# A change to a kernel

A Trainium2 kernel in raw Bass. Each change is traced through the code before it is run; then its result is given, and at the end why.

## The inputs

From the reference program:

~~~python
kernel_name = 'mk_flamingo_gated_d1_seqx_r4_7e499d'
~~~

The reference program's inputs, by name, type and shape:

~~~text
x: float32 [16, 128, 512]
ctx_2048: float32 [16, 128, 512]
g_xattn: float32 [1]
g_ffn: float32 [1]
L0_xattn_gamma: float32 []
L0_ffn_down_w: float32 [512, 256]
L0_ffn_down_b: float32 [256]
L0_ffn_up_w: float32 [256, 512]
L0_ffn_up_b: float32 [512]
L0_ffn_router_w: float32 [512, 8]
L0_ffn_router_b: float32 [8]
L0_ffn_shared_w1: float32 [256, 256]
L0_ffn_shared_b1: float32 [256]
L0_ffn_shared_w2: float32 [256, 256]
L0_ffn_shared_b2: float32 [256]
L0_ffn_core_w: float32 [512, 512]
L0_ffn_core_b: float32 [512]
L0_ffn_e0_w1: float32 [256, 256]
L0_ffn_e0_b1: float32 [256]
L0_ffn_e0_w2: float32 [256, 256]
L0_ffn_e0_b2: float32 [256]
L0_ffn_e1_w1: float32 [256, 512]
L0_ffn_e1_b1: float32 [512]
L0_ffn_e1_w2: float32 [512, 256]
L0_ffn_e1_b2: float32 [256]
L0_ffn_e2_w1: float32 [256, 768]
L0_ffn_e2_b1: float32 [768]
L0_ffn_e2_w2: float32 [768, 256]
L0_ffn_e2_b2: float32 [256]
L0_ffn_e3_w1: float32 [256, 1024]
L0_ffn_e3_b1: float32 [1024]
L0_ffn_e3_w2: float32 [1024, 256]
L0_ffn_e3_b2: float32 [256]
L0_ffn_e4_w1: float32 [256, 256]
L0_ffn_e4_b1: float32 [256]
L0_ffn_e4_w2: float32 [256, 256]
L0_ffn_e4_b2: float32 [256]
L0_ffn_e5_w1: float32 [256, 512]
L0_ffn_e5_b1: float32 [512]
L0_ffn_e5_w2: float32 [512, 256]
L0_ffn_e5_b2: float32 [256]
L0_ffn_e6_w1: float32 [256, 768]
L0_ffn_e6_b1: float32 [768]
L0_ffn_e6_w2: float32 [768, 256]
L0_ffn_e6_b2: float32 [256]
L0_ffn_e7_w1: float32 [256, 1024]
L0_ffn_e7_b1: float32 [1024]
L0_ffn_e7_w2: float32 [1024, 256]
L0_ffn_e7_b2: float32 [256]
~~~

## The kernel

This version passes the check below. Parts that the changes do not touch are left out, as marked.

~~~python
from contextlib import ExitStack
import numpy as np
import concourse.bass as bass
from concourse import mybir
F32 = mybir.dt.float32
F16 = mybir.dt.float16
U32 = mybir.dt.uint32
I32 = mybir.dt.int32
ALU = mybir.AluOpType
ACT = mybir.ActivationFunctionType
AX = mybir.AxisListType
P = 128
B, D, L = 16, 128, 512
NH, DH = 8, 16
QUADS = NH // 2
LB = L // P
SCALE = DH ** -0.5
EPS = 1e-5
HID = [256, 512, 768, 1024, 256, 512, 768, 1024]
E = len(HID)
LAT = 256
NT = sum(HID) // P
# ... lines 23 to 35 left out
K_ID, K_M1, K_M2, K_ME, K_MO, K_PH, K_IOTA, K_COST, K_E = 0, 128, 256, 384, 385, 386, 388, 396, 428
NCONST = 460
G4 = 4
NG = B // G4
BLK = 256
# ... lines 41 to 49 left out
    def __init__(self, sem, step=1):
        self.sem, self.step, self.value, self.at = sem, step, 0, {}
    def plan(self, *key, n=1):
        self.value += self.step * n
        self.at[key] = self.value
class Clock:
    def __init__(self, eng, period, setup, apart=False):
        self.eng, self.turn, self.period, self.setup = eng, None, period, setup
        self.apart = apart
    def wait(self, tally, *key, apart=False):
        if key not in tally.at:
            assert self.turn is None and key[0] < 0
            return
        v = tally.at[key]
        if self.turn is not None:
            later = (key[0] + self.period,) + key[1:]
            v = v + self.turn * (tally.at[later] - v)
            if apart or self.apart:
                v = self.eng.to_reg(v)
                self.eng.wait_ge(self.setup.sem, self.setup.value)
        self.eng.wait_ge(tally.sem, v)
    def index(self, n):
        return n if self.turn is None else n + self.turn * self.period
# ... lines 73 to 79 left out
    rest = [kt(g(n)).reshape(P, -1) for n in ("down_w", "core_w", "up_w")]
    wall = np.ascontiguousarray(np.concatenate(w1 + w2 + rest, 1))
    col = lambda n: f(g(n)).reshape(-1, P).T
    bcol = np.ascontiguousarray(np.concatenate(
        [col(n + "b1") for n in experts] + [col("down_b")] + half_columns([col(f"e{e}_b1") for e in range(E)]), 1))
    b2 = np.zeros((P, LAT), np.float32)
    for e in range(E):
        b2[e] = f(g(f"e{e}_b2"))
    b2[E] = f(g("shared_b2"))
    rw = np.zeros((P, LB, 32), np.float32)
# ... lines 90 to 101 left out
def constants():
# ... lines 103 to 120 left out
    packed = [e + 8 * (HALVES[e] - 1) + 16 * HBASE[e] + 256 * FIRST[e] for e in range(E)]
# ... lines 122 to 128 stand in the diff
    with ExitStack() as whole:
        ps = lambda n, s, c: c.enter_context(nc.psum_tensor(n, s, F32))
        sb = lambda n, s, d=F32, c=whole: c.enter_context(nc.sbuf_tensor(n, s, d))
        sem = lambda n: whole.enter_context(nc.semaphore(n))
        keep = {
            "cst": sb("cst", [P, NCONST]), "whi": sb("whi", [P, NCOL], F16), "wlo": sb("wlo", [P, NCOL], F16),
            "gate": sb("gate", [P, 6]),
# ... lines 136 to 144 stand in the diff
                    tail, rest = parts_b[name](eng)
                    parts_a[name](eng, tail)
# ... lines 147 to 149 left out
            block.tensor(both("tensor"))
# ... lines 151 to 157 stand in the diff
    X, XA, u = keep["X"], keep["XA"], keep["u"]
    xt = [X[:, i, :] for i in range(2)]
    ct = [X[:, 2 + i, :] for i in range(2)]
    wst = [v[:, :, :].rearrange("p t q -> p (t q)")[:, 0:WCH] for v in (XA, u)]
    stacks = lambda i: [A(f"{n}{i}", [P, 2, QUADS, L], F16) for n in ("QS", "KS")] + [A(f"VT{i}", [P, LB, 2, QUADS, 32])]
# ... lines 163 to 165 left out
    qf, stats = A("qf", [P, L]), A("stats", [P, 6])
    pair.append(stacks(1))
    QS, KS, VT = zip(*pair)
# ... lines 169 to 171 left out
    mv = [A(f"mv{i}", [P, 2]) for i in range(2)]
# ... lines 173 to 175 left out
    cme = A("cme", [P, 2])
# ... lines 177 to 182 stand in the diff
    T = lambda n, step=1: Tally(sem(n), step)
    t_cst, t_gates, t_one, t_vt, t_gate = T("a_cst", 16), T("a_gates", 16), T("a_ones", 16), T("a_vt"), T("a_gate")
    t_set = [T(f"a_set{i}") for i in range(2)]
    t_x, t_c, t_wl = ([T(f"{n}_in{i}", 16) for i in range(2)] for n in ("x", "ctx", "w"))
    t_sq, t_sk = T("q_out", 16), T("k_out", 16)
# ... lines 188 to 194 stand in the diff
    t_max, t_dve, t_pool = T("dve_max"), T("dve_small"), T("pool")
    t_cst.plan("all")
    STEPS, BEHIND = 8, 8
    def pe_jobs(w):
        jobs = []
# ... lines 200 to 229 left out
                t_ring.plan(*k); t_use.plan(*k)
# ... lines 231 to 250 stand in the diff
            t_pool.plan(*k)
# ... lines 252 to 256 left out
        if 0 <= w < B:
            t_wl[w % 2].plan(w)
# ... lines 259 to 269 stand in the diff
            body(ck, w)
        with eng.Fori(0, (B - 6) // 2) as turn:
# ... lines 272 to 274 left out
        ck.turn = None
# ... lines 276 to 281 stand in the diff
            ck.wait(stored, b)
            ck.wait(t_ring, b - 2, "st", 4 * g + 3, 3)
# ... lines 284 to 291 left out
        def load_x(ck, b):
            ck.wait(t_pool, b - 2, "qf")
            sp.dma_start(xt[b % 2], x[ck.index(b)]).then_inc(t_x[b % 2].sem, 16)
        def load_ctx(ck, b):
            ck.wait(t_pool, b - 2, "kl")
            ck.wait(t_ring, b - 2, "vt", 1)
            sp.dma_start(ct[b % 2], ctx_kv[ck.index(b)]).then_inc(t_c[b % 2].sem, 16)
        def load_weights(ck, n):
# ... lines 300 to 306 stand in the diff
                load_ctx(ck, 0)
                for dst, src in ((gate[:, 0:1], gx.partition_broadcast(P)),
                                 (gate[:, 1:2], gf.partition_broadcast(P)), (gate[:, 2:3], gamma.partition_broadcast(P))):
                    sp.dma_start(dst, src).then_inc(t_gates.sem, 16)
# ... lines 311 to 328 left out
            if b < B:
                for side in ((0, 1) if w < 0 else (1, 0)):
                    scr, parts, t_, last = ((sq, qhl, t_sq, "ql"), (sk, khl, t_sk, "kl"))[side]
                    ck.wait(t_pool, b, last)
                    sp.dma_start(scr[ck.index(b)].rearrange("t p q -> p t q"), parts[b % 2][:, :, :]).then_inc(t_.sem, 16)
# ... lines 334 to 353 stand in the diff
        def ring_free(ck, key):
# ... lines 355 to 413 left out
    def scalar(act, tail):
# ... lines 415 to 421 left out
        def body(ck, w):
# ... lines 423 to 425 left out
            for kind, b, *rest in pe_jobs(w):
# ... lines 427 to 448 left out
                if kind == "st":
# ... lines 450 to 453 left out
                    if row:
                        max_row(ck, *row)
                        row = None
                elif kind == "m":
# ... lines 458 to 463 left out
                    row = b, g
# ... lines 465 to 470 left out
            if row:
                max_row(ck, *row)
# ... lines 473 to 478 stand in the diff
                ck.wait(t_x[b % 2], b)
                dve.bn_stats(stats[:, :], xt[i]).then_inc(t_dve.sem, 1)
# ... lines 481 to 486 stand in the diff
                dve.reciprocal(rc[:, :], dc[:, :]).then_inc(t_dve.sem, 1)
        def body(ck, w):
            todo = dve_small(w)
# ... lines 490 to 493 left out
            if 0 <= w < B:
# ... lines 495 to 507 stand in the diff
            pool.memset(VT[i][:, :, :, :, :], 1.0).then_inc(t_vt.sem, 1)
        pool.wait_ge(t_cst.sem, 16)
        def job(ck, b, what):
            i = b % 2
            done = lambda ins: ins.then_inc(t_pool.sem, 1)
# ... lines 513 to 520 left out
            elif what == "num":
                ck.wait(t_pool, b, "nb")
                done(pool.tensor_tensor(tn[:, :], tn[:, :], ao[i][:, :], ALU.add))
            elif what == "att":
# ... lines 525 to 530 stand in the diff
            elif what == "veps":
                done(pool.tensor_scalar(v[:, 1:2], m[:, 1:2], EPS, None, ALU.add))
# ... lines 533 to 559 left out
        def body(ck, w):
# ... lines 561 to 563 left out
            if w < 0:
                pool.wait_ge(t_gate.sem, 1)
                pool.tensor_tensor(gate[:, 5:6], gate[:, 3:4], gate[:, 2:3], ALU.mult).then_inc(t_gate.sem, 1)
# ... lines 567 to 572 stand in the diff
    def free_early(eng):
        eng.wait_ge(t_ring.sem, t_ring.at[B - 2, "st", 7, 3])
        eng.wait_ge(t_pv.sem, t_pv.at[B - 2, 7])
        eng.wait_ge(t_sq.sem, t_sq.value)
        eng.wait_ge(t_sk.sem, t_sk.value)
    def free_products(eng):
        eng.wait_ge(t_pv.sem, t_pv.value)
        eng.wait_ge(t_use.sem, t_use.value)
        eng.wait_ge(t_ev.sem, t_ev.value)
# ... lines 582 to 597 stand in the diff
    X, XA, u = keep["X"], keep["XA"], keep["u"]
    gsc = nc.dram_tensor("g_rows", [DUMP + BLK, 2 * LAT], F16, kind="Internal").ap()
    ysc = nc.dram_tensor("y_rows", [NJ * BLK, LAT], F32, kind="Internal").ap()
    xbs = nc.dram_tensor("xb_rows", [B, P, L], F32, kind="Internal").ap()
    uh, ul = A("uh", [P, LB, L], F16), A("ul", [P, LB, L], F16)
# ... lines 603 to 611 stand in the diff
    red = A("red", [P, 8, G4])
# ... lines 613 to 618 left out
    rk, pk, slf = A("rk", [P, G4, E]), A("pk", [P, 2, G4, E]), A("slf", [P, NG, 2, G4])
# ... lines 620 to 628 left out
    ti = tmp[1].bitcast(I32)[:, NJ * E:NJ * (E + 6)].rearrange("p (n j) -> p n j", n=6)
# ... lines 630 to 641 stand in the diff
    ah, al = ([uv[:, (2 * k + i) * 1024:(2 * k + i + 1) * 1024].rearrange("p (n q) -> p n q", n=4) for i in range(2)] for k in range(2))
    af = [flat(X)[:, i * 1024:(i + 1) * 1024].rearrange("p (n q) -> p n q", n=4) for i in range(2)]
# ... lines 644 to 646 left out
    Y = [ps(f"Y{i}", [P, G4, LAT], c) for i in range(2)]
    EH = [ps(f"EH{i}", [P, 2, L], c) for i in range(2)]
    H = [EH[i // 2][:, i % 2, :] for i in range(4)]
# ... lines 650 to 656 stand in the diff
    t_pe, t_act, t_dve, t_pool = T("f_pe"), T("f_act"), T("f_dve"), T("f_pool")
    t_sc = [T(f"scatter_out{i}", 16) for i in range(2)]
# ... lines 659 to 664 left out
    R_ = lambda names: [("r", n) for n in names]
    route_a = ["psum", "prcp", "pp"] + [f"max{t}" for t in range(G4)] + [f"idx{t}" for t in range(G4)] + \
              ["tif", "m1", "m2", "ms", "dz", "cs", "ca"]
    route_b = ["rk", "p1", "p2", "sl", "su"]
    route_c = ["e1", "g1", "g2", "G1", "G2", "G"]
    tables = ["nf", "nz", "ni", "nb", "H", "c1", "c2", "c3", "ex", "dx", "A", "M1", "r1", "M2", "r2", "pki", "D", "valid",
# ... lines 671 to 714 stand in the diff
    bank = lambda *o: H[place[o] % 4]
# ... lines 716 to 733 left out
    for what in PLACES:
# ... lines 735 to 764 left out
    t_z, t_zd, t_zp = T("f_z"), T("f_zd"), T("f_zp")
    def wait(eng, tally, *key):
        if key in tally.at:
# ... lines 768 to 788 stand in the diff
                             (lp[:, :], coreb.partition_broadcast(P)),
                             (rbb[:, :, :], rb.unsqueeze(0).broadcast_to([G4, E]).partition_broadcast(P))):
                sp.dma_start(dst, src).then_inc(t_in.sem, 16)
        def rest():
# ... lines 793 to 807 stand in the diff
            sp.wait_ge(t_zd.sem, 9)
# ... lines 809 to 812 left out
            wait(sp, t_dve, NG - 1, "r", "ro")
# ... lines 814 to 821 stand in the diff
                    wait(sp, t_pe, "E", j - 4, "h", 1)
                sp.dma_start_transpose(gT[j % 4], gsc[bass.ds(at, BLK), :]).then_inc(t_gt[j % 4].sem, 16)
            for j in range(3):
                load(j)
            sp.wait_ge(t_xs.sem, t_xs.value)
# ... lines 827 to 846 left out
    def tensor(pe):
        def three(dst, wc, mh, ml, first, last, swap=False, skip=False):
# ... lines 849 to 852 left out
        def bias_products(lo, hi):
            for n in range(lo, hi, 4):
                for k, (g_, w_, q) in enumerate((g_, w_, q) for g_, w_ in ((gbh, whi), (gbl, whi), (gbh, wlo)) for q in range(4)):
                    wc = slice(C_W2 + (n + q) * LAT, C_W2 + (n + q + 1) * LAT)
                    m = pe.matmul(Y[0][32 * q:32 * q + 32, 0, :], g_[:, n + q, :], w_[:, wc],
                                  start=(n == 0 and k < 4), stop=(n == NT - 4 and k >= 8))
            return m
        def bank_free(o):
            n = place[o] - 4
            if n >= 0:
# ... lines 863 to 871 left out
                else:
                    wait(pe, t_act, q, name, i)
        def do(r, name, i):
            if (r, name, i) in place:
                bank_free((r, name, i))
# ... lines 877 to 886 stand in the diff
                    m = pe.matmul(dst[32 * k:32 * k + 32, :], rws[:, k, :], uf[:, k, :], start=True, stop=True)
            elif name == "lt":
                wait(pe, t_act, r, "lg", 0)
# ... lines 890 to 898 left out
            elif name == "a":
                if i == 0:
                    for k in range(2):
                        wait(pe, t_pool, r, "gh", k)
                        wait(pe, t_dve, r, "gl", k)
                for k in range(2):
                    c0 = C_W1 + (FIRST[E] + i) * LAT + k * P
                    m = three(dst, slice(c0, c0 + P), gh[:, k, :], gl[:, k, :], k == 0, k == 1)
# ... lines 907 to 914 stand in the diff
# ... lines 915 to 954 left out
        def hidden(j, v):
            wait(pe, t_gt[j % 4], j)
            g = gT[j % 4]
            for n in range(2):
# ... lines 959 to 964 left out
                for s in range(2):
                    tile = 2 * n + s
                    dst = EH[j % 2][:, n, s * BLK:(s + 1) * BLK]
# ... lines 968 to 971 left out
        def output(j, v):
# ... lines 973 to 987 left out
            m.then_inc(t_pe.sem, 1)
# ... lines 989 to 1011 stand in the diff
            at = {}
# ... lines 1013 to 1047 left out
    def scalar(act):
# ... lines 1049 to 1094 left out
        def before_17():
            ends["early"](act)
            act.wait_ge(t_in.sem, t_in.value)
            act.activation(gb[:, :], bc[:, 0:NT], ACT.Gelu).then_inc(t_z.sem, 1)
        def columns(j):
            v = act.value_load(bo[0:1, j:j + 1], min_val=0, max_val=8 * (sum(HALVES) - 1))
            if j >= 2:
# ... lines 1102 to 1123 stand in the diff
            columns(0)
            for j in range(NJ):
                for n in range(2):
                    wait(act, t_pe, "E", j, "h", n)
# ... lines 1128 to 1145 left out
    def vector(dve):
# ... lines 1147 to 1152 left out
        def route(r, what):
# ... lines 1154 to 1164 left out
            if what == "lsub":
# ... lines 1166 to 1172 stand in the diff
                return dve.reciprocal(R(2), R(1))
# ... lines 1174 to 1203 left out
                return dve.tensor_tensor(rk[:, :, :], bank(r, "rk", 0)[:, 0:G4 * E].rearrange("p (t e) -> p t e", e=E),
                                         k2(K2_BASE).unsqueeze(1).broadcast_to([P, G4, E]), ALU.add)
# ... lines 1206 to 1237 left out
                return dve.tensor_copy(nf[:, :], bank(r, "tot", 0)[:, 0:E])
# ... lines 1239 to 1336 left out
        def do(r, name, i):
            if name == "ul":
                wait(dve, t_act, r, "uT", i)
                wait(dve, t_act, r, "uh", i)
                wait(dve, t_pe, r - 1, "h", 1)
                m = dve.tensor_tensor(ul[:, i, :], uf[:, i, :], uh[:, i, :], ALU.subtract)
            elif name == "gl":
                wait(dve, t_act, r, "h", i)
                wait(dve, t_pool, r, "gh", i)
                m = dve.tensor_tensor(gl[:, i, :], gf_[:, i, :], gh[:, i, :], ALU.subtract)
            elif name == "gul":
                wait(dve, t_act, r, "guh", i)
                m = dve.tensor_tensor(gul[:, i, :], uf[:, i, :], guh[:, i, :], ALU.subtract)
            elif name == "sal":
# ... lines 1351 to 1362 stand in the diff
                m = dve.scalar_tensor_tensor(out=xb[r % 2][:, i, :], in0=bank(r, "core", i), scalar=gate[:, 4:5],
                                             in1=xb[r % 2][:, i, :], op0=ALU.mult, op1=ALU.add)
            elif name == "r":
                m = route(r, i)
# ... lines 1367 to 1374 stand in the diff
            dve.tensor_tensor(rbb[:, :, :], rbb[:, :, :], cst[:, K_COST:K_COST + G4 * E].rearrange("p (t e) -> p t e", t=G4),
                              ALU.subtract).then_inc(t_zd.sem, 1)
        def before_17():
            dve.wait_ge(t_zd.sem, 3)
            dve.wait_ge(t_z.sem, 1)
# ... lines 1380 to 1388 left out
        def rest():
            ends["products"](dve)
            dve.memset(Gp[:, :, :], 0.0).then_inc(t_zd.sem, 1)
            dve.wait_ge(t_zd.sem, 4)
            dve.memset(Gp[:, :, E:E + 1], 1.0).then_inc(t_zd.sem, 1)
            dve.tensor_copy(ident16, ident).then_inc(t_zd.sem, 1)
# ... lines 1395 to 1412 stand in the diff
            for j in range(NJ + 1):
# ... lines 1414 to 1504 left out
    def gpsimd(pool):
        cast = lambda dst, src, by=1.0: pool.tensor_scalar(dst, src, by, 1.0, ALU.mult, ALU.mult)
        base = cst[:, K_E:K_E + G4 * E]
        def do(r, name, i):
            if name == "sc":
                wait(pool, t_act, r, "row", i)
                wait(pool, t_dve, r, "r", "su")
                for k in range(2):
                    pool.indirect_dma_start(out=gsc[:, :], out_offset=bass.IndirectOffsetOnAxis(ap=slots[:, r, k, i:i + 1], axis=0),
                                            in_=rows[i % 2][:, :], in_offset=None).then_inc(t_sc[i % 2].sem, 16)
                return
            if name == "gh":
                wait(pool, t_act, r, "h", i)
                wait(pool, t_pe, r - 1, "rt", G4 - 1)
                m = cast(gh[:, i, :], gf_[:, i, :])
            elif name == "sah":
                wait(pool, t_act, r, "a", i)
                wait(pool, t_pe, r - 1, "y", i)
# ... lines 1523 to 1566 stand in the diff
                    wait(pool, t_act, "E", j, n)
                    if j >= 2:
                        wait(pool, t_pe, "E", j - 2, "y")
# ... lines 1570 to 1573 left out
            for g in range(NG):
                for i, t in enumerate(C_GROUPS[g]):
                    if g >= 1:
                        wait(pool, t_dve, "C", g - 1, "y2", i)
                    for k in range(2):
# ... lines 1579 to 1590 stand in the diff
    from concourse.bass_utils import run_bass_kernel_spmd
    nc = bacc.Bacc("TRN2", target_bir_lowering=False, num_devices=1)
    wall, bcol, b2, rw = pack(inputs)
# ... lines 1594 to 1606 left out
~~~

## The check

Each version is built for the chip and then run in the instruction-level simulator with its race detector on. The run must end, and the outputs must be finite and agree with the reference within bounds. A version can fail by a data race, a semaphore race, a deadlock, NaN or inf, wrong values, a read of memory that it has not written, or a refusal by the build. The simulator fills memory that was never written with NaN and refuses most reads of bytes that still belong to an earlier tile.

## Change 1, to the kernel above

~~~diff
--- before.py
+++ after.py
@@ -122,7 +122,8 @@
     d[:, K2_PACK:K2_PACK + E] = np.diff([0] + packed)
     return c
 def program(nc, x, ctx_kv, gx, gf, gamma, wall, bcol, b2, rw, rb, upb, coreb, const, ones, out):
-    att = nc.dram_tensor("att_scratch", [B, P, L], F32, kind="Internal").ap()
+    x1s = nc.dram_tensor("x1_rows", [B, P, L], F32, kind="Internal").ap()
+    us = nc.dram_tensor("u_rows", [B, P, L], F32, kind="Internal").ap()
     sq = nc.dram_tensor("q_scratch", [B, 2, P, L], F16, kind="Internal").ap()
     sk = nc.dram_tensor("k_scratch", [B, 2, P, L], F16, kind="Internal").ap()
     sd = nc.dram_tensor("den_scratch", [B, 2, NH, L], F32, kind="Internal").ap()
@@ -136,9 +137,9 @@
             "X": sb("X", [P, G4, L]), "XA": sb("XA", [P, G4, L]), "u": sb("u", [P, G4, L]),
         }
         with ExitStack() as c:
-            parts_a, ends = attention(nc, c, keep, sb, ps, sem, x, ctx_kv, gx, gf, gamma, wall, const, ones, att, sq, sk, sd)
+            parts_a, ends = attention(nc, c, keep, sb, ps, sem, x, ctx_kv, gx, gf, gamma, wall, const, ones, x1s, us, sq, sk, sd)
         with ExitStack() as c:
-            parts_b = ffn(nc, c, keep, sb, ps, sem, ends, x, att, bcol, b2, rw, rb, upb, coreb, const, out)
+            parts_b = ffn(nc, c, keep, sb, ps, sem, ends, x1s, us, bcol, b2, rw, rb, upb, coreb, const, out)
             block = c.enter_context(nc.Block())
             def both(name):
                 def run(eng):
@@ -151,7 +152,7 @@
             block.scalar(both("scalar"))
             block.vector(both("vector"))
             block.gpsimd(both("gpsimd"))
-def attention(nc, c, keep, sb, ps, sem, x, ctx_kv, gx, gf, gamma, wall, const, ones, att, sq, sk, sd):
+def attention(nc, c, keep, sb, ps, sem, x, ctx_kv, gx, gf, gamma, wall, const, ones, x1s, us, sq, sk, sd):
     cst, whi, wlo, gate = keep["cst"], keep["whi"], keep["wlo"], keep["gate"]
     ident = cst[:, K_ID:K_ID + P]
     A = lambda n, s, d=F32: sb(n, s, d, c)
@@ -177,6 +178,7 @@
     dc, rc = A("dc", [P, NH * L // P]), A("rc", [P, NH * L // P])
     rd = A("rd", [P, L])
     ao = [A(f"ao{i}", [P, L]) for i in range(2)]
+    xr, statx, mvx, lnx = A("xr", [P, L]), A("statx", [P, 6]), A("mvx", [P, 2]), A("lnx", [P, 4])
     nat = [ps(f"nat{i}", [P, 2, L], c) for i in range(2)]
     ring = [ps(f"ring{i}", [P, L], c) for i in range(3)]
     pv = ps("pv", [P, L], c)
@@ -188,7 +190,7 @@
     t_stk = [T(f"stack_in{g}", 16) for g in range(2)]
     t_m = [T(f"max_row_in{g}", 16) for g in range(2)]
     t_ds, t_dc, t_rs, t_rb = T("den_out", 16), T("den_in", 16), T("recip_out", 16), T("recip_in", 16)
-    t_st = T("att_out", 16)
+    t_st, t_xr, t_us = T("x1_out", 16), T("x_again", 16), T("u_out", 16)
     t_nat, t_ring, t_pv = T("pe_nat"), T("pe_ring"), T("pe_pv")
     t_use, t_ev = T("act_ring"), T("act_evac")
     t_wh = T("act_whi")
@@ -231,20 +233,23 @@
     place = {k: n for n, k in enumerate(ring_keys)}
     def dve_small(w):
         return ([(w + 1, "stats"), (w + 1, "aggr")] if w + 1 < B else []) + \
-               ([(w - 2, "recip")] if w >= 2 else [])
+               ([(w - 3, "xstats"), (w - 3, "xaggr")] if w >= 3 else []) + \
+               ([(w - 2, "recip")] if 2 <= w < B + 2 else [])
     def pool_jobs(w):
         jobs = []
         if w + 1 < B:
             keys, queries = ("kh", "kl"), ("negm", "veps", "rstd", "rs", "qf", "qh", "ql")
             jobs += [(w + 1, n) for n in (queries + keys if w < 0 else keys + queries)]
-        if w >= 2:
+        if w >= 3:
+            jobs += [(w - 3, n) for n in ("xnegm", "xveps", "xrstd", "u")]
+        if 2 <= w < B + 2:
             jobs += [(w - 2, n) for n in ("na", "nb", "num")]
         if 0 <= w < B:
             jobs += [(w, "wlo")]
-        if w >= 2:
-            jobs += [(w - 2, "att")]
+        if 2 <= w < B + 2:
+            jobs += [(w - 2, "att"), (w - 2, "x1")]
         return jobs
-    for w in range(-1, B + 2):
+    for w in range(-1, B + 3):
         for k in dve_small(w):
             t_dve.plan(*k)
         for k in pool_jobs(w):
@@ -259,11 +264,13 @@
             t_wh.plan(w)
             for g in range(2):
                 t_m[g].plan(w)
-        if w >= 2:
+        if 2 <= w < B + 2:
             t_ds.plan(w - 2, n=2)
             t_rb.plan(w - 2)
-            for t_ in (t_dc, t_rs, t_st):
+            for t_ in (t_dc, t_rs, t_st, t_xr):
                 t_.plan(w - 2)
+        if w >= 3:
+            t_us.plan(w - 3)
     def over_windows(eng, body, tail, apart=False):
         ck = Clock(eng, 2, t_cst, apart)
         for w in range(-1, 4):
@@ -276,6 +283,7 @@
         for w in range(B - 2, B + 2):
             tail.get(w, lambda: None)()
             body(ck, w)
+    late = {}
     def sync(sp, tail):
         def stack(ck, b, g, side):
             scr, dst, parts, stored = ((sq, QS[b % 2], (0, 1, 0), t_sq), (sk, KS[b % 2], (0, 0, 1), t_sk))[side]
@@ -300,7 +308,7 @@
             ck.wait(t_pool, n - 2, "wlo")
             sp.dma_start(wst[n % 2], wall[:, bass.ds(ck.index(n) * WCH, WCH)]).then_inc(t_wl[n % 2].sem, 16)
         def body(ck, w):
-            b, t = w + 1, w - 2
+            b, t, s = w + 1, w - 2, w - 3
             if w < 0:
                 load_x(ck, 0)
                 sp.dma_start(cst[:, :], const[:, 0:NCONST]).then_inc(t_cst.sem, 16)
@@ -334,20 +342,29 @@
                 stack(ck, b, 0, 0 if w < 0 else 1)
                 stack(ck, b, 0, 1 if w < 0 else 0)
             tail.get((w, "loads"), lambda: None)()
+            if s >= 0:
+                ck.wait(t_pool, s, "u")
+                sp.dma_start(us[ck.index(s)], xr[:, :]).then_inc(t_us.sem, 16)
             if t >= 0:
                 ck.wait(t_dve, t, "recip")
                 sp.dma_start(sd[ck.index(t), 1].rearrange("h (s q) -> (h s) q", s=P // NH), rc[:, :]).then_inc(t_rs.sem, 16)
+                ck.wait(t_us, t - 1)
+                sp.dma_start(xr[:, :], x[ck.index(t)]).then_inc(t_xr.sem, 16)
                 ck.wait(t_rs, t)
                 ck.wait(t_pool, t - 1, "att")
                 sp.dma_start(rd[:, :], sd[ck.index(t), 1].unsqueeze(1).broadcast_to([NH, DH, L])).then_inc(t_rb.sem, 16)
-                ck.wait(t_pool, t, "att")
-                sp.dma_start(att[ck.index(t)], ao[t % 2][:, :]).then_inc(t_st.sem, 16)
+                ck.wait(t_pool, t, "x1")
+                sp.dma_start(x1s[ck.index(t)], ao[t % 2][:, :]).then_inc(t_st.sem, 16)
             if b < B:
                 stack(ck, b, 1, 1)
                 stack(ck, b, 1, 0)
             if w < 0:
                 row_of_ones(0)
                 row_of_ones(1)
+        def last_u():
+            sp.wait_ge(t_pool.sem, t_pool.at[B - 1, "u"])
+            sp.dma_start(us[B - 1], xr[:, :]).then_inc(t_us.sem, 16)
+        late["sync"] = last_u
         over_windows(sp, body, tail, apart=True)
     def tensor(pe, tail):
         pe.wait_ge(t_cst.sem, 16)
@@ -473,6 +490,7 @@
         over_windows(act, body, tail)
     def vector(dve, tail):
         dve.memset(KS[0][:, :, :, :], 0.0).then_inc(t_set[0].sem, 1)
+        PLACED = {1: ("stats",), 2: ("aggr",), 5: ("xstats",), 6: ("xaggr",), 9: ("recip",)}
         def small(ck, b, what):
             i = b % 2
             if what == "stats":
@@ -481,6 +499,13 @@
             elif what == "aggr":
                 ck.wait(t_dve, b, "stats", apart=True)
                 dve.bn_aggr(mv[i][:, :], stats[:, :]).then_inc(t_dve.sem, 1)
+            elif what == "xstats":
+                ck.wait(t_pool, b, "x1")
+                dve.bn_stats(statx[:, :], ao[i][:, :]).then_inc(t_dve.sem, 1)
+            elif what == "xaggr":
+                ck.wait(t_dve, b, "xstats", apart=True)
+                ck.wait(t_pool, b - 1, "xveps", apart=True)
+                dve.bn_aggr(mvx[:, :], statx[:, :]).then_inc(t_dve.sem, 1)
             else:
                 ck.wait(t_dc, b)
                 ck.wait(t_rs, b - 1)
@@ -495,13 +520,17 @@
                 for k in range(16):
                     ck.wait(t_nat, w, k)
                     dve.tensor_reduce(mx[:, 2 * k:2 * k + 2], nat[k % 2][:, :, :], AX.X, ALU.max).then_inc(t_max.sem, 1)
-                    if todo and (k in (1, 2) and todo[0][1] != "recip" or k == 9):
+                    if todo and (todo[0][1] in PLACED.get(k, ())):
                         small(ck, *todo.pop(0))
             for job in todo:
                 small(ck, *job)
             if w < 0:
                 dve.memset(KS[1][:, :, :, :], 0.0).then_inc(t_set[1].sem, 1)
                 dve.memset(QS[1][:, :, :, :], 0.0).then_inc(t_set[1].sem, 1)
+        def last_stats():
+            for what in ("xstats", "xaggr"):
+                small(Clock(dve, 2, t_cst), B - 1, what)
+        late["vector"] = last_stats
         over_windows(dve, body, tail)
     def gpsimd(pool, tail):
         for i in range(2):
@@ -525,6 +554,21 @@
                 ck.wait(t_rb, b)
                 ck.wait(t_pool, b, "num")
                 done(pool.tensor_tensor(ao[i][:, :], tn[:, :], rd[:, :], ALU.mult))
+            elif what == "x1":
+                ck.wait(t_xr, b)
+                ck.wait(t_pool, b, "att")
+                done(pool.tensor_tensor(ao[i][:, :], ao[i][:, :], xr[:, :], ALU.add))
+            elif what == "xnegm":
+                ck.wait(t_dve, b, "xaggr")
+                done(pool.tensor_scalar(lnx[:, 0:1], mvx[:, 0:1], -1.0, None, ALU.mult))
+            elif what == "xveps":
+                done(pool.tensor_scalar(lnx[:, 1:2], mvx[:, 1:2], EPS, None, ALU.add))
+            elif what == "xrstd":
+                ck.wait(t_pool, b, "xveps")
+                done(pool.tensor_tensor(lnx[:, 2:3], lnx[:, 1:2], cst[:, K_PH:K_PH + 1], ALU.pow))
+            elif what == "u":
+                ck.wait(t_pool, b, "xrstd")
+                done(pool.tensor_scalar(xr[:, :], ao[i][:, :], lnx[:, 0:1], lnx[:, 2:3], ALU.add, ALU.mult))
             elif what == "negm":
                 ck.wait(t_dve, b, "aggr")
                 done(pool.tensor_scalar(v[:, 0:1], m[:, 0:1], -1.0, None, ALU.mult))
@@ -567,6 +611,10 @@
                 pool.wait_ge(t_gate.sem, 2)
                 pool.tensor_scalar(cme[:, 0:2], cst[:, K_ME:K_ME + 2], gate[:, 5:6], None, ALU.mult).then_inc(t_gate.sem, 1)
                 pool.wait_ge(t_gate.sem, 3)
+        def last_norm():
+            for what in ("xnegm", "xveps", "xrstd", "u"):
+                job(Clock(pool, 2, t_cst), B - 1, what)
+        late["gpsimd"] = last_norm
         over_windows(pool, body, tail, apart=True)
     def free_stacks(eng):
         eng.wait_ge(t_ring.sem, t_ring.at[B - 2, "st", 7, 3])
@@ -582,16 +630,19 @@
     def free_hosts(eng):
         eng.wait_ge(t_pool.sem, t_pool.at[B - 2, "wlo"])
         eng.wait_ge(t_ring.sem, t_ring.at[B - 1, "vt", 1])
+    def free_weights(eng):
+        eng.wait_ge(t_pool.sem, t_pool.at[B - 1, "wlo"])
     def free_all(eng):
         eng.wait_ge(t_st.sem, t_st.value)
     def stored(eng, b):
         eng.wait_ge(t_st.sem, t_st.at[b,])
+        eng.wait_ge(t_us.sem, t_us.at[b,])
     def scores_read(eng):
         eng.wait_ge(t_max.sem, t_max.value)
     return ({"sync": sync, "tensor": tensor, "scalar": scalar, "vector": vector, "gpsimd": gpsimd},
-            {"stacks": free_stacks, "early": free_early, "products": free_products, "hosts": free_hosts, "all": free_all,
-             "stored": stored, "scores": scores_read})
-def ffn(nc, c, keep, sb, ps, sem, ends, x, att, bcol, b2, rw, rb, upb, coreb, const, out):
+            {"stacks": free_stacks, "early": free_early, "products": free_products, "hosts": free_hosts, "weights": free_weights, "all": free_all,
+             "stored": stored, "scores": scores_read, "late": late})
+def ffn(nc, c, keep, sb, ps, sem, ends, x1s, us, bcol, b2, rw, rb, upb, coreb, const, out):
     cst, whi, wlo, gate = keep["cst"], keep["whi"], keep["wlo"], keep["gate"]
     ident = cst[:, K_ID:K_ID + P]
     A = lambda n, s, d=F32: sb(n, s, d, c)
@@ -603,9 +654,8 @@
     bc, b2s, rws = A("bc", [P, NTS + 2]), A("b2s", [P, LAT]), A("rws", [P, LB, 32])
     rbb, tb, lp = A("rbb", [P, G4, E]), A("tb", [P, L]), A("lp", [P, L])
     gb, zs, Z = A("gb", [P, NT]), A("zs", [P, LAT]), A("Z", [P, LAT])
-    st, mv, lnv = A("st4", [P, G4, 6]), A("mv4", [P, G4, 2]), A("ln4", [P, 2, G4])
     uf = A("uf", [P, LB, L])
-    gbs = XA[:, :, :].rearrange("p t q -> p (t q)").bitcast(F16)
+    gbs = u[:, :, :].rearrange("p t q -> p (t q)").bitcast(F16)
     gbh, gbl = (gbs[:, k * NT * 32:(k + 1) * NT * 32].rearrange("p (n c) -> p n c", c=32) for k in range(2))
     gf_, gh, gl = A("gf", [P, 2, L]), A("gh", [P, 2, L], F16), A("gl", [P, 2, L], F16)
     lg, pe_, pp, t8, t8i = A("lg", [P, G4, E]), A("pexp", [P, G4, E]), A("pp", [P, G4, E]), A("top", [P, G4, 8]), A("topi", [P, G4, 8], U32)
@@ -630,12 +680,12 @@
     sah = [b2s[:, :].bitcast(F16), A("sah1", [P, L], F16)[:, :]]
     sal = [A(f"sal{i}", [P, L], F16)[:, :] for i in range(2)]
     rows = [A(f"rows{i}", [P, 2 * LAT], F16) for i in range(2)]
-    acc = A("acc", [P, B, LAT])
     guh, gul = A("guh", [P, LB, L], F16), A("gul", [P, LB, L], F16)
     XB = A("XB", [P, G4, L])
     ysb = [A(f"ysb{i}", [P, 2, LAT]) for i in range(2)]
+    acc = A("acc", [P, B, LAT])
     sa = [y[:, :, :].rearrange("p a c -> p (a c)") for y in ysb]
-    xb = [X, XB]
+    xb, ub = [X, XB], [XA, u]
     flat = lambda v: v[:, :, :].rearrange("p a c -> p (a c)")
     gT = [flat(XA).bitcast(F16)[:, i * 1024:(i + 1) * 1024].rearrange("p (k q) -> p k q", k=4) for i in range(4)]
     uv = flat(u).bitcast(F16)
@@ -650,7 +700,7 @@
     RT = [Y[1][:, 2 * i:2 * i + 2, :].rearrange("p t q -> p (t q)").bitcast(F16) for i in range(2)]
     EY = [Y[1][:, 2 * i:2 * i + 2, :] for i in range(2)]
     T = lambda n, step=1: Tally(sem(n), step)
-    t_in, t_xx, t_xs = T("f_in", 16), T("f_x", 16), T("f_xb_out", 16)
+    t_in, t_xx, t_uu, t_xs = T("f_in", 16), T("f_x", 16), T("f_u", 16), T("f_xb_out", 16)
     t_in.plan("all", n=6)
     t_in2 = T("f_in2", 16)
     t_in2.plan("all", n=2)
@@ -671,44 +721,36 @@
               "e", "h", "t", "f", "b", "sub", "ro0", "ro1", "ro2", "ro", "wo0", "wo", "bo0", "bo", "flag"]
     four = lambda name: [(name, k) for k in range(4)]
     def seq(engine, r):
-        cur = lambda ops: [(r, *o) for o in ops if r >= 0]
-        nxt = lambda ops: [(r + 1, *o) for o in ops if r + 1 < NG]
+        cur = lambda ops: [(r, *o) for o in ops if r < NG]
+        old = lambda ops: [(r - 1, *o) for o in ops if r > 0]
         if engine == "pe":
-            return cur([("a", 0), ("a", 1), ("core", 0), ("rt", 0), ("rt", 1), ("rk", 0)]) + \
-                (cur([("tot", 0)]) if r == NG - 1 else []) + \
-                cur([("core", 1)]) + nxt(four("uT")) + cur([("core", 2)]) + nxt([("lg", 0)]) + \
-                cur([("rt", 2), ("rt", 3), ("gt", 0), ("y", 0), ("y", 1)]) + nxt([("lt", 0)]) + cur([("core", 3)]) + nxt([("h", 0), ("h", 1)])
+            return cur(four("uT")) + old([("core", 0), ("core", 1)]) + cur([("lg", 0), ("h", 0), ("lt", 0), ("h", 1)]) + \
+                old([("core", 2), ("core", 3)]) + cur([("a", 0), ("a", 1), ("rk", 0)]) + \
+                (cur([("tot", 0)]) if r == NG - 1 else []) + cur(four("rt")[:2] + [("gt", 0)] + four("rt")[2:] + [("y", 0), ("y", 1)])
         if engine == "act":
-            return cur([("a", 0), ("a", 1), ("row", 0), ("row", 1)]) + nxt([(n, k) for k in range(LB) for n in ("uT", "uh")]) + \
-                nxt([("lg", 0)]) + cur([("row", 2), ("row", 3), ("gt", 0), ("acc", 0), ("acc", 1)]) + \
-                nxt(four("gu") + four("guh")) + nxt([("h", 0), ("h", 1)])
+            return cur([(n, k) for k in range(LB) for n in ("uT", "uh")] + [("lg", 0)] + four("gu") + [("h", 0), ("h", 1)]) + \
+                cur([("a", 0), ("a", 1), ("row", 0), ("row", 1), ("gt", 0)] + four("guh") + [("row", 2), ("row", 3), ("acc", 0), ("acc", 1)])
         if engine == "dve":
-            return cur(R_(route_a)) + cur([("sal", 0), ("sal", 1)]) + cur(R_(route_b)) + \
-                (cur(R_(tables)) if r == NG - 1 else []) + cur([("core", 0)]) + cur(R_(route_c)) + \
-                nxt(four("stats") + four("aggr")) + cur([("core", 1)]) + nxt(four("ul")) + cur([("core", 2)]) + \
-                nxt(R_(["lred", "lb", "lmx", "lsub"])) + cur([("core", 3)]) + nxt(four("gul")) + nxt([("gl", 0), ("gl", 1)])
-        return nxt(four("x1")) + cur([("sah", 0), ("sah", 1), ("e2", 0)]) + \
-            nxt([("negm", 0), ("rstd", 0), ("rstd", 1)] + four("u")) + cur(four("sc")) + nxt(four("xb")) + \
-            nxt(four("pexp")) + nxt([("gh", 0), ("gh", 1)])
+            return cur(four("ul")) + old([("core", 0), ("core", 1)]) + cur(R_(["lred", "lb", "lmx", "lsub"])) + \
+                cur(R_(route_a)) + cur([("gl", 0), ("gl", 1)]) + old([("core", 2), ("core", 3)]) + cur(R_(route_b)) + \
+                (cur(R_(tables[:2])) if r == NG - 1 else []) + cur(R_(route_c)) + cur([("sal", 0), ("sal", 1)]) + cur(four("gul")) + \
+                (cur(R_(tables[2:])) if r == NG - 1 else [])
+        return cur([("pexp", 0), ("gh", 0), ("gh", 1), ("e2", 0)] + four("xb") + [("sah", 0), ("sah", 1)] + four("sc"))
     ENGINES = (("pe", t_pe), ("act", t_act), ("dve", t_dve), ("pool", t_pool))
-    first_part = {"act": (["uT", "uh"], ["lg", "gu", "guh", "h"]), "dve": (["stats", "aggr"], ["ul", "r", "gul", "gl"]),
-                  "pool": (["x1", "negm", "rstd", "u"], ["pexp", "gh", "xb"]), "pe": (["uT"], ["lg", "lt", "h"])}
-    first = {n: [o for names in first_part[n] for o in seq(n, -1) if o[1] in names] for n, _ in ENGINES}
-    first["act"] = [o for o in first["act"] if o[1] not in ("gu", "guh")] + [o for o in first["act"] if o[1] in ("gu", "guh")]
-    first["dve"] = [o for o in first["dve"] if o[1] != "gul"] + [o for o in first["dve"] if o[1] == "gul"]
-    first["pool"] = [o for o in first["pool"] if o[1] != "xb"] + [o for o in first["pool"] if o[1] == "xb"]
+    BODIES = range(NG + 1)
     for name, tally in ENGINES:
-        for o in first[name] + [o for r in range(NG) for o in seq(name, r)]:
+        for o in [o for r in BODIES for o in seq(name, r)]:
             if o[1] != "sc":
                 tally.plan(*o)
     for r in range(NG):
-        t_xx.plan(r, n=2)
+        t_xx.plan(r)
+        t_uu.plan(r)
         for t in range(G4):
             t_sc[t % 2].plan(r, t, n=2)
         if r < NG - 1:
             t_xs.plan(r, n=G4)
     ring = []
-    for o in first["pe"] + [o for r in range(NG) for o in seq("pe", r)]:
+    for o in [o for r in BODIES for o in seq("pe", r)]:
         if o[1] in ("uT", "lg", "lt", "h", "a", "gt", "core", "rk", "tot"):
             ring.append(o)
     place = {o: n for n, o in enumerate(ring)}
@@ -768,21 +810,21 @@
             eng.wait_ge(tally.sem, tally.at[key])
         else:
             assert key[0] in (-1, NG) or key[0] == "C" and key[1] < 0, key
-    def pick(name, *names):
-        return [o for o in first[name] if o[1] in names]
     def sync(sp):
-        def loads(r):
-            for t in range(G4):
-                wait(sp, t_pool, r - 1, "x1", t)
+        def load_u(r):
+            ends["stored"](sp, (r + 1) * G4 - 1)
+            if r >= 2:
+                wait(sp, t_pe, r - 2, "uT", LB - 1)
+            sp.dma_start(ub[r % 2][:, :, :], us[r * G4:(r + 1) * G4].rearrange("t p q -> p t q")).then_inc(t_uu.sem, 16)
+        def load_x(r):
+            ends["stored"](sp, (r + 1) * G4 - 1)
             if r >= 2:
                 wait(sp, t_xs, r - 2)
-            rows_ = slice(r * G4, (r + 1) * G4)
-            sp.dma_start(xb[r % 2][:, :, :], x[rows_].rearrange("t p q -> p t q")).then_inc(t_xx.sem, 16)
-            sp.dma_start(XA[:, :, :], att[rows_].rearrange("t p q -> p t q")).then_inc(t_xx.sem, 16)
+            sp.dma_start(xb[r % 2][:, :, :], x1s[r * G4:(r + 1) * G4].rearrange("t p q -> p t q")).then_inc(t_xx.sem, 16)
         def in_15():
             ends["hosts"](sp)
-            ends["stored"](sp, G4 - 1)
-            loads(0)
+            load_u(0)
+            load_x(0)
         def before_16():
             ends["stacks"](sp)
             for dst, src in ((bc[:, :], bcol[:, 0:NTS + 2]), (b2s[:, :], b2), (rws[:, :, :], rw), (tb[:, :], upb.partition_broadcast(P)),
@@ -793,15 +835,19 @@
             ends["products"](sp)
             sp.dma_start(cs2[:, :], const[:, NCONST:NCONST + NCONST2]).then_inc(t_in2.sem, 16)
             sp.dma_start(tabs[:, :], bcol[:, NTS + 2:NTS + 2 + 8 * sum(HALVES)]).then_inc(t_in2.sem, 16)
+            load_x(1)
             sp.wait_ge(t_z.sem, 4)
-            ends["all"](sp)
-            for r in range(NG):
-                if r + 1 < NG:
-                    loads(r + 1)
-                if r < NG - 1:
-                    for t in range(G4):
-                        wait(sp, t_dve, r, "core", t)
-                        sp.dma_start(xbs[r * G4 + t], xb[r % 2][:, t, :]).then_inc(t_xs.sem, 16)
+            load_u(1)
+            load_u(2)
+            ends["late"]["sync"]()
+            for r in range(NG - 1):
+                if r == 1:
+                    load_u(3)
+                if r >= 1:
+                    load_x(r + 1)
+                for t in range(G4):
+                    wait(sp, t_dve, r, "core", t)
+                    sp.dma_start(xbs[r * G4 + t], xb[r % 2][:, t, :]).then_inc(t_xs.sem, 16)
             zeros = zrow.unsqueeze(1).broadcast_to([P, 2, 2 * LAT])
             blocks = lambda d: d.rearrange("(a p) c -> p a c", p=P)
             wait(sp, t_dve, NG - 1, "r", "nz")
@@ -814,8 +860,7 @@
             for i in range(2):
                 sp.wait_ge(t_sc[i].sem, t_sc[i].value)
             sp.wait_ge(t_zr.sem, 16 * (E + 1))
-            for t in range(G4):
-                wait(sp, t_pool, NG - 1, "x1", t)
+            wait(sp, t_pe, NG - 1, "uT", LB - 1)
             def load(j):
                 at = sp.value_load(ro[0:1, j:j + 1], min_val=0, max_val=DUMP)
                 if j >= 4:
@@ -877,10 +922,9 @@
                 dst = bank(r, name, i)
             if name == "uT":
                 if i == 0:
-                    for t in range(G4):
-                        wait(pe, t_pool, r, "u", t)
+                    wait(pe, t_uu, r)
                 for t in range(G4):
-                    m = pe.transpose(dst[:, t * P:t * P + P], u[:, t, i * P:i * P + P], ident)
+                    m = pe.transpose(dst[:, t * P:t * P + P], ub[r % 2][:, t, i * P:i * P + P], ident)
             elif name == "lg":
                 for k in range(LB):
                     wait(pe, t_act, r, "uT", k)
@@ -907,8 +951,10 @@
             elif name == "rt":
                 if i >= 2:
                     wait(pe, t_act, r, "row", i - 2)
+                elif r >= 1:
+                    wait(pe, t_act, r - 1, "row", i + 2)
                 else:
-                    wait(pe, t_act, r - 1, "row", i + 2)
+                    pe.wait_ge(t_z.sem, 7)
                 for n, g_ in enumerate((gh, gl)):
                     for k in range(2):
                         c0 = (2 * n + k) * P
@@ -989,23 +1035,22 @@
         def rest():
             ends["scores"](pe)
             ends["products"](pe)
-            for o in pick("pe", "uT"):
+            for o in seq("pe", 0):
+                if o[1] == "rk":
+                    pe.wait_ge(t_z.sem, 5)
+                    pe.matmul(Y[1][:, 0, :], cst[:, K_M1:K_M1 + P], zs[:, :], start=True, stop=False)
+                    pe.matmul(Y[1][:, 0, :], cst[:, K_M2:K_M2 + P], b2s[:, :], start=False, stop=True).then_inc(t_z.sem, 1)
+                    pe.wait_ge(t_in2.sem, t_in2.value)
+                    pe.wait_ge(t_zd.sem, 6)
                 do(*o)
-            pe.wait_ge(t_z.sem, 3)
-            bias_products(0, 12)
-            for o in pick("pe", "lg"):
-                do(*o)
-            bias_products(12, 24)
-            for o in pick("pe", "lt", "h"):
-                do(*o)
-            bias_products(24, NT).then_inc(t_z.sem, 1)
-            pe.wait_ge(t_z.sem, 5)
-            pe.matmul(Y[1][:, 0, :], cst[:, K_M1:K_M1 + P], zs[:, :], start=True, stop=False)
-            pe.matmul(Y[1][:, 0, :], cst[:, K_M2:K_M2 + P], b2s[:, :], start=False, stop=True).then_inc(t_z.sem, 1)
-            pe.wait_ge(t_z.sem, 7)
-            pe.wait_ge(t_zd.sem, 6)
-            pe.wait_ge(t_in2.sem, t_in2.value)
-            for r in range(NG):
+                if o[1:] == ("uT", LB - 1):
+                    pe.wait_ge(t_z.sem, 3)
+                    bias_products(0, 12)
+                elif o[1:] == ("h", 0):
+                    bias_products(12, 24)
+                elif o[1:] == ("h", 1):
+                    bias_products(24, NT).then_inc(t_z.sem, 1)
+            for r in BODIES[1:]:
                 for o in seq("pe", r):
                     do(*o)
             wait(pe, t_dve, NG - 1, "r", "wo")
@@ -1102,22 +1147,20 @@
                 wait(act, t_act, "E", j - 2, 1)
             act.copy(bcur[:, j % 2, :], tabs[:, bass.ds(v, 8)]).then_inc(t_bc.sem, 1)
         def rest():
-            for o in pick("act", "uT", "uh"):
-                do(*o)
-            act.wait_ge(t_zp.sem, 1)
-            ends["products"](act)
-            for o in pick("act", "lg", "h"):
-                do(*o)
-            act.wait_ge(t_z.sem, 4)
-            act.copy(zs[:, :], Y[0][:, 0, :]).then_inc(t_z.sem, 1)
-            act.wait_ge(t_z.sem, 6)
-            act.copy(Z[:, :], Y[1][:, 0, :]).then_inc(t_z.sem, 1)
-            ends["all"](act)
-            for o in pick("act", "gu", "guh"):
-                do(*o)
-            for r in range(NG):
+            for r in BODIES:
                 for o in seq("act", r):
+                    if o == (0, "lg", 0):
+                        act.wait_ge(t_zp.sem, 1)
+                        ends["products"](act)
+                    elif o == (0, "acc", 0):
+                        ends["all"](act)
                     do(*o)
+                    if o == (0, "h", 1):
+                        act.wait_ge(t_z.sem, 4)
+                        act.copy(zs[:, :], Y[0][:, 0, :]).then_inc(t_z.sem, 1)
+                    elif o == (0, "a", 1):
+                        act.wait_ge(t_z.sem, 6)
+                        act.copy(Z[:, :], Y[1][:, 0, :]).then_inc(t_z.sem, 1)
             wait(act, t_dve, NG - 1, "r", "bo")
             act.wait_ge(t_in2.sem, t_in2.value)
             act.wait_ge(t_xs.sem, t_xs.value)
@@ -1166,7 +1209,7 @@
                 own("lmx")
                 return dve.tensor_tensor(lg[:, :, :], lg[:, :, :], wide(R(0)), ALU.subtract)
             if what == "psum":
-                wait(dve, t_pool, r, "pexp", G4 - 1)
+                wait(dve, t_pool, r, "pexp", 0)
                 return dve.tensor_reduce(R(1), pe_[:, :, :], AX.X, ALU.add)
             if what == "prcp":
                 own("psum")
@@ -1351,12 +1394,6 @@
                 wait(dve, t_pool, r, "sah", i)
                 m = dve.scalar_tensor_tensor(out=sal[i], in0=sa[i], scalar=0.1, in1=sah[i],
                                              op0=ALU.mult, op1=ALU.subtract)
-            elif name == "stats":
-                wait(dve, t_pool, r, "x1", i)
-                m = dve.bn_stats(st[:, i, :], xb[r % 2][:, i, :])
-            elif name == "aggr":
-                wait(dve, t_dve, r, "stats", i)
-                m = dve.bn_aggr(mv[:, i, :], st[:, i, :])
             elif name == "core":
                 wait(dve, t_pe, r, "core", i)
                 wait(dve, t_pool, r, "xb", i)
@@ -1367,8 +1404,7 @@
             m.then_inc(t_dve.sem, 1)
         def before_16():
             ends["stacks"](dve)
-            for o in pick("dve", "stats", "aggr"):
-                do(*o)
+            ends["weights"](dve)
             dve.memset(gbh[:, :, :], 0.0).then_inc(t_zd.sem, 1)
             dve.memset(gbl[:, :, :], 0.0).then_inc(t_zd.sem, 1)
             dve.wait_ge(t_in.sem, t_in.value)
@@ -1395,18 +1431,16 @@
             dve.memset(carry[:, 0, :], 0.0).then_inc(t_zd.sem, 1)
             dve.memset(hc[:, :, :], 0.0).then_inc(t_zd.sem, 1)
             dve.wait_ge(t_zd.sem, 8)
-            for o in pick("dve", "ul", "r", "gl"):
-                do(*o)
-            ends["all"](dve)
-            for o in pick("dve", "gul"):
-                do(*o)
             dve.wait_ge(t_in2.sem, t_in2.value)
-            for r in range(NG):
+            for r in BODIES:
                 if r == 1:
-                    dve.wait_ge(t_z.sem, 7)
                     dve.memset(zrow, 0.0).then_inc(t_zd.sem, 1)
                 for o in seq("dve", r):
+                    if o == (0, "gl", 0):
+                        ends["late"]["vector"]()
                     do(*o)
+                if r == 0:
+                    dve.wait_ge(t_z.sem, 7)
             wait(dve, t_dve, NG - 1, "r", "flag")
             dve.memset(ysb[1][:, :, :], 0.0).then_inc(t_zd.sem, 1)
             dve.wait_ge(t_zd.sem, 10)
@@ -1523,44 +1557,29 @@
                 m = cast(sah[i], sa[i], 0.1)
             elif name == "pexp":
                 wait(pool, t_dve, r, "r", "lsub")
-                m = pool.tensor_tensor(pe_[:, i, :], base[:, 0:E], lg[:, i, :], ALU.pow)
+                m = pool.tensor_tensor(pe_[:, :, :], base.rearrange("p (t e) -> p t e", t=G4), lg[:, :, :], ALU.pow)
             elif name == "e2":
                 wait(pool, t_dve, r, "r", "dz")
                 m = pool.tensor_tensor(red[:, 4, :], base[:, 0:G4], red[:, 3, :], ALU.pow)
             elif name == "xb":
-                wait(pool, t_pool, r, "u", i)
+                wait(pool, t_xx, r)
                 if r == 0 and i == 0:
                     pool.wait_ge(t_zp.sem, 2)
                 m = pool.tensor_tensor(xb[r % 2][:, i, :], xb[r % 2][:, i, :], tb[:, :], ALU.add)
-            elif name == "x1":
-                wait(pool, t_xx, r)
-                m = pool.tensor_tensor(xb[r % 2][:, i, :], xb[r % 2][:, i, :], XA[:, i, :], ALU.add)
-            elif name == "negm":
-                wait(pool, t_dve, r, "aggr", G4 - 1)
-                m = pool.tensor_scalar(lnv[:, 0, :], mv[:, :, 0], -1.0, 1.0, ALU.mult, ALU.mult)
-            elif name == "rstd" and i == 0:
-                m = pool.tensor_scalar(lnv[:, 1, :], mv[:, :, 1], EPS, None, ALU.add)
-            elif name == "rstd":
-                wait(pool, t_pool, r, "rstd", 0)
-                m = pool.tensor_tensor(lnv[:, 1, :], lnv[:, 1, :], cst[:, K_PH:K_PH + 1].broadcast_to([P, G4]), ALU.pow)
-            elif name == "u":
-                wait(pool, t_pool, r, "rstd", 1)
-                wait(pool, t_pe, r - 1, "uT", LB - 1)
-                m = pool.tensor_scalar(u[:, i, :], xb[r % 2][:, i, :], lnv[:, 0, i:i + 1], lnv[:, 1, i:i + 1], ALU.add, ALU.mult)
             m.then_inc(t_pool.sem, 1)
         def before_att_14():
-            for o in pick("pool", "x1", "negm", "rstd", "u"):
-                do(*o)
             pool.wait_ge(t_in.sem, t_in.value)
             pool.tensor_tensor(tb[:, :], tb[:, :], lp[:, :], ALU.add).then_inc(t_zp.sem, 1)
             pool.wait_ge(t_zp.sem, 1)
             pool.tensor_scalar(tb[:, :], tb[:, :], gate[:, 4:5], 1.0, ALU.mult, ALU.mult).then_inc(t_zp.sem, 1)
         def rest():
-            for o in pick("pool", "xb"):
-                do(*o)
-            ends["all"](pool)
-            for r in range(NG):
+            ends["products"](pool)
+            for r in BODIES:
                 for o in seq("pool", r):
+                    if o == (0, "e2", 0):
+                        ends["late"]["gpsimd"]()
+                    elif o == (0, "sah", 0):
+                        pool.wait_ge(t_z.sem, 6)
                     do(*o)
             for j in range(NJ):
                 for n in range(2):
@@ -1579,12 +1598,7 @@
                         pool.indirect_dma_start(out=yg[i][:, k * LAT:(k + 1) * LAT], out_offset=None, in_=ysc[:, :],
                                                 in_offset=bass.IndirectOffsetOnAxis(ap=places[:, t // G4, k, t % G4:t % G4 + 1], axis=0)
                                                 ).then_inc(t_yg[i].sem, 16)
-        def before_att_15():
-            pool.wait_ge(t_zp.sem, 2)
-            ends["products"](pool)
-            for o in pick("pool", "pexp", "gh"):
-                do(*o)
-        return {(B - 2, "att"): before_att_14, (B - 1, "att"): before_att_15}, rest
+        return {(B - 2, "att"): before_att_14}, rest
     return {"sync": sync, "tensor": tensor, "scalar": scalar, "vector": vector, "gpsimd": gpsimd}
 def kernel(**inputs):
     import concourse.bacc as bacc
~~~

### Trace

1. Hunks in order.
 - `program`, signatures: `att` is replaced by `x1s` and `us`.
 - Attention tiles: `xr`, `statx`, `mvx`, `lnx` are added after `ao`, about 2.1 KiB.
 - Tallies: `t_xr`, `t_us` are added; `dve_small` and `pool_jobs` gain window w-3 jobs; planning runs to w = B+2.
 - Sync: a `us` store, a second load of x into `xr`, the store of `x1`, and `last_u`.
 - Vector and Pool: `xstats`, `xaggr`, `x1`, `xnegm`, `xveps`, `xrstd`, `u`, with late versions for b = 15.
 - `ends`: `weights` and `late` are new; `stored` also waits on `t_us`.
 - ffn: norm tiles removed, `gbs` moves from XA to u, `acc` is allocated after `ysb`, `ub = [XA, u]`, `seq` is reordered over five bodies, `pexp` becomes one op, `first` and `pick` are gone.

2. Do planning and emission agree? Peeled windows are -1..3, the loop has (16-6)//2 = 5 turns of two, so 4..13, then 14..17. At w = 17, s = 14. Window 18 plans only `xstats`, `xaggr` and the four norm jobs and `us` of 15. `last_stats`, `last_norm` and `last_u` emit exactly those. Counts match.

3. Are the loop's waits still linear? `v + self.turn * (tally.at[later] - v)` assumes a constant stride. Pool windows hold 16 jobs at w = 2 and 20 from w = 3, so the right stride is 40. A key planned in window 2 ahead of the new jobs would step by 36. Visible keys at w = 4: `t - 1, "att"` is window 3; `b - 1, "xveps"` is window 3; `b, "x1"` is window 3; all step by 40. `load_x` waits `b - 2, "qf"`. With an argument w+1 that key is in window 2, with w+2 it is in window 3. The call at `w < 0` is `load_x(ck, 0)` for window -1's own use, which suggests the steady call loads one ahead; the steady call is left out. Even the lookback of `wlo` by two windows gives 2+20+18 = 40. No visible key breaks.

4. Ownership of `xr`. Sync waits `t_pool, s, "u"`, stores, then `ck.wait(t_us, t - 1)` before the x load. At t = 0 the key is negative and the assertion permits it. Pool `x1` waits `t_xr`; `u` waits `xrstd` of the same b, later than `x1` on the same counter, so its overwrite is ordered.

5. Ownership of `ao`, `statx`, `mvx`. `xstats` waits `x1`; Pool `xnegm` waits `xaggr`, so the Vector read of `ao` ends before Pool moves on to later groups. `xaggr` waits `xveps` of b-1, which closes the `mvx` overwrite, since `xnegm` is earlier. `xstats(b)` waits `x1(b)`, which follows `u(b-1)` and hence `xaggr(b-1)`. Ordered. The `t_st` wait before `ao` is reused is on left-out lines, and the tally still counts one per group.

6. Could windows deadlock? In window w, sync now waits for `u(w-3)`, which needs `xaggr` at k = 6; it next waits `recip` at k = 9 of that same window, so the new wait comes no later. Pool reaches `u` after the key and query jobs, whose inputs precede it. Vector's queue order stats, aggr, xstats, xaggr, recip matches `PLACED`; at w = 15 there is no stats job and xstats still pops at k = 5. No cycle.

7. Host buffers. XA is `wst[0]`, last used by n = 14; `hosts` waits `wlo` of 14. u is `wst[1]`, last used by n = 15; Vector runs `ends["weights"](dve)` before the memset of `gbh`. `gbs` takes 2·40·32 = 2560 of 4096 halves. `load_u(1)` overwrites u only after `sp.wait_ge(t_z.sem, 4)`, signalled by the last bias product. `load_u(2)` waits uT of 0, `load_u(3)` uT of 1. gT into XA waits uT of 3. Closed.

8. First ffn body, by engine. Vector runs route_a, late statistics, gl. Pool runs pexp, gh, late norm, e2. Pool waits `xaggr`, which follows route_a; would route_a need e2? `e2` waits "dz", and the exponential's natural user is `e1` in route_c; bodies of cs and ca are left out. PE waits t_z 5 before rk, from ACT after h1; Z is written at t_z 6 after ACT's a1; rt of group 0 waits 7. b2s is overwritten by sah only after t_z 6. zrow is memset after t_z 7, and the count of 9 in `t_zd` is unchanged.

9. The PSUM ring of four banks in body r+1: uT0-3, core0, core1, lg, h0, lt, h1, core2, core3, a0, a1, rk (then tot in the last group), gt. lt needs core0 evacuated, which Vector does before lred; rk needs core2, which Vector does after gl, before its rk. core needs `xb(r)` from Pool's previous body. No cycle. `load_x(r+1)` waits `t_xs` of r-1, issued one turn earlier.

10. gul moved after sal. Old gul(r) preceded gl(r) for r >= 1, so uT(r+1) was ordered after it through "a". Now ACT's uT(r+1) can overwrite `uf` while gul(r) reads it, unless ACT waits on gul. ACT's uT lines are left out. Other such hazards carry explicit keyed waits, for instance `wait(dve, t_pe, r - 1, "h", 1)` in ul. Not decidable from the print. Overwriting gul while core(r-1) reads is closed: guh follows ACT's gt, after PE's core3.

11. Tiles laid over attention's last buffers. `acc` waits `ends["all"]`, which is t_st only, not t_us, while the final us store reads xr. acc follows y, which follows sah, which follows late `u` on Pool; that orders Pool and Vector accesses, but not the completion of that DMA. Whether acc's 4 KiB for group 0 or 1 covers xr depends on offsets with left-out tiles. XB, loaded after products, likewise needs to sit below tn and ao; moving `acc` behind it lowers it by 16 KiB, which fits that aim.

12. Removed names: `pexp, G4 - 1` becomes `pexp, 0` in psum; the removed waits on "x1" and "u" are replaced by t_xx and t_uu. No visible stale key remains. Pool's operands are all SBUF; the growth is small and norm tiles leave ffn.

13. Weighing: no certain fault follows from the printed lines. The open places are a possible race on uf (step 10) and on xr under acc (step 11). The riskiest new access is load_u into u over the bias operands, closed by the wait for t_z 4. The forecast is a pass, with a data race as the main alternative.

Verdict before the run: it passes the check (chance of passing: 63 in 100).

### Result

The version failed with a semaphore race.

~~~text
SemaphoreRace: PE (I-3505) waits for semaphore $137 f_u >= 32, which can be met by SP (I-686) (incremented it to 32) and also by SP (I-690) (incremented it to 48): on hardware the wait may pass after either.
~~~

## Trying a fix

The message says that PE's wait for `f_u` >= 32, the one before group 1's transposes, can be met by SP's increments to 32 and to 48. These are `load_u(1)` and `load_u(2)`, planned on the one tally `t_uu`. Before `load_u(2)` SP waits only for "stored" and for "uT" of group 0, which proves load 0 landed and not load 1. Parts of both may fill the count. The change's new `t_uu` with two buffers in flight set this off. Likewise `load_x(1)` does not wait on `t_xx` for `load_x(0)`. Each load must follow its predecessor's completion. A wait inside both helpers covers every call and needs no new semaphore.

~~~diff
--- before.py
+++ after.py
@@ -813,4 +813,5 @@
     def sync(sp):
         def load_u(r):
+            wait(sp, t_uu, r - 1)
             ends["stored"](sp, (r + 1) * G4 - 1)
             if r >= 2:
@@ -818,4 +819,5 @@
             sp.dma_start(ub[r % 2][:, :, :], us[r * G4:(r + 1) * G4].rearrange("t p q -> p t q")).then_inc(t_uu.sem, 16)
         def load_x(r):
+            wait(sp, t_xx, r - 1)
             ends["stored"](sp, (r + 1) * G4 - 1)
             if r >= 2:
~~~

Each increment of `f_u` and `f_x` now comes after the one before it, so neither PE's nor Pool's wait can be met early. For r = 0 the key is -1, which the helper permits. The added waits depend only on loads already issued, so they close no cycle, and no count changes. The risk is a second fault hidden so far: `uf` read by the moved "gul", or `xr` under `acc`, which waits only for `t_st`. Chance of passing: 57 in 100.

The patched version passed the check.

The run confirms that the two waits quiet the reported race; it was not on a chip, and the `t_xx` wait was never tested alone. The patch cures the fault and gives up overlap between successive loads of one tally. "Each load must follow its predecessor's completion" is too strong: a tally per `r % 2` for `t_uu` and `t_xx` would also do. The suspicions on `uf` and `xr` stay open.

## Why change 1 failed

The rule is on the Trainium skill's DMA page: the engines that carry a DMA finish and increment independently, so two DMAs in flight on one semaphore can satisfy a wait before the earlier one has landed. A chip is harmed too: uT of group 1 could transpose stale parts of `u`. Before the change, `loads(r + 1)` waited for Pool's `x1` of r, which had waited on `t_xx`.

The trace in hindsight. Step 7 is right about the bytes but stopped short. It cited "`load_u(2)` waits uT of 0" and closed on the reuse of the `XA` and `u` bytes, without asking which loads can add to `t_uu` at the same time. The printed lines sufficed.

Step 9 did not ask this for `f_x` either: it weighed the `t_xs` wait for deadlock and buffer reuse, not for what else can add to the tally. No run reported a race there.

Step 12 accepted `t_xx` and `t_uu` as replacements for the removed waits on "x1", though the "x1" wait had also serialised the loads. Step 13's statement that no certain fault follows from the printed lines is therefore false.

Step 3 also miscounted, which played no part in the failure: `pool_jobs` gives 15 jobs at w = 2 and 19 at w = 3, so the stride is 38, not 40, and a key ahead of the new jobs would step by 34, not 36. The open suspicions of steps 10 and 11 concern lines that the patch does not touch. The passing run reported neither, and says nothing of a chip.

To carry over. When a change lets loads run further ahead on one DMA semaphore, check for each wait value that every load which the value does not count is ordered after that wait, or after the completion of the loads that it counts. Loads counted by one and the same wait may overlap. A wait that protects the destination buffer may concern an older load.
